# A change to a kernel

A Trainium2 kernel in raw Bass. Each change is traced through the code before it is run; then its result is given, and at the end why.

## The inputs

The reference program's inputs, by name, type and shape:

~~~text
x: float32 [50000, 256]
src: int32 [25000]
dst: int32 [25000]
edge_weight: float32 [25000]
L0_gnn_W: float32 [256, 256]
L1_gnn_W1: float32 [256, 1024]
L1_gnn_b1: float32 [1024]
L1_gnn_gamma: float32 [1024]
L1_gnn_beta: float32 [1024]
L1_gnn_W2: float32 [1024, 256]
L1_gnn_b2: float32 [256]
~~~

## The kernel

This version passes the check below. Parts that the changes do not touch are left out, as marked.

~~~python
def gnn_program(nc, x, src, dst, edge_weight, W, W1, b1, gamma, beta, W2, b2, out):
    from contextlib import ExitStack
    import concourse.bass as bass
    from concourse import mybir
    F32, F32R, I32 = mybir.dt.float32, mybir.dt.float32r, mybir.dt.int32
    ALU = mybir.AluOpType
    ACT = mybir.ActivationFunctionType
    P = 128
    N, D = x.shape
    E = src.shape[0]
    HID = W1.shape[1]
    KB = D // P
    MB = HID // P
    EPS = 1e-5
    QUAD = 4
    COLS = -(-E // (P * QUAD)) * QUAD
    GROUPS = COLS // QUAD
    FULL_EDGE_ROWS = E // COLS
    LAST_EDGES = E - FULL_EDGE_ROWS * COLS
    assert FULL_EDGE_ROWS == P - 1
    EVEN_ROWS = FULL_EDGE_ROWS // 16 * 16
# ... lines 22 to 27 stand in the diff
    ROWS = 4
    CHUNK = P * ROWS
    FULL_CHUNKS = N // CHUNK
    TAIL_NODES = N - FULL_CHUNKS * CHUNK
    TAIL_ROWS = 3
    TAIL_P = TAIL_NODES // TAIL_ROWS
# ... lines 34 to 39 stand in the diff
    COPY_PIECES = 10
    COPY_PARTS = 2500
    assert N * D % (COPY_PIECES * COPY_PARTS) == 0
    x1_table = nc.dram_tensor("x1_table", (N + DUMP_ROWS, D), F32, kind="Internal").ap()
    agg_table = nc.dram_tensor("agg_table", (N + DUMP_ROWS, D), F32, kind="Internal").ap()
    hT_table = nc.dram_tensor("hT_table", (2, D, CHUNK), F32, kind="Internal").ap()
    def full_chunks(table):
        return table[0:FULL_CHUNKS * CHUNK, :].rearrange("(c p j) d -> c p (j d)", p=P, j=ROWS)
    def tail_chunk(table):
        return table[FULL_CHUNKS * CHUNK:N, :].rearrange("(p j) d -> p (j d)", j=TAIL_ROWS)
    with ExitStack() as ctx:
        def sb(name, shape, dt=F32):
            return ctx.enter_context(nc.sbuf_tensor(name, shape, dt))
        def sem(name):
            return ctx.enter_context(nc.semaphore(name))
# ... lines 55 to 57 left out
        zeros = sb("zeros", [P, ZERO_LEN])
        eps_col = sb("eps_col", [P, 1])
        before = sb("before", [P, P])
# ... lines 61 to 72 left out
        node_stats = [sb(f"node_stats{s}", [P, ROWS, 6]) for s in range(2)]
        chunk_moments = [sb(f"chunk_moments{s}", [P, ROWS, 2]) for s in range(2)]
        node_moments = sb("node_moments", [P, CHUNKS, ROWS, 2])
        norm_now = [sb(f"norm_now{s}", [P, 2, ROWS]) for s in range(2)]
# ... lines 77 to 87 left out
        def carve(arena, start, *shape):
            size = 1
            for n in shape:
                size *= n
            names = "abcd"[:len(shape)]
            flat = arena[:, start:start + size]
            tile = flat.rearrange(f"p ({' '.join(names)}) -> p {' '.join(names)}", **dict(zip(names, shape))) if len(shape) > 1 else flat
            return tile, start + size
        SLOT = QUAD * D
        LOADS = 4
        with ExitStack() as edge_stage:
            def edge_sb(name, shape, dt=F32):
                return edge_stage.enter_context(nc.sbuf_tensor(name, shape, dt))
            edge_tiles = edge_sb("edge_tiles", [P, (RING[1] + 5) * SLOT])
            edge_same = edge_sb("edge_same", [P, 2 * QUAD * QUAD * P + 2 * QUAD * P], F32R)
            edge_ring = edge_sb("edge_ring", [P, (RING[0] - RING[1]) * SLOT])
            edge_rows = edge_sb("edge_rows", [P, 4 * SLOT + 2 * KB * QUAD * P], F32R)
        BOTH_LAYERS = (RING[1] + 5) * SLOT + 2 * QUAD * QUAD * P + 2 * QUAD * P
        ring = [carve(edge_tiles, s * SLOT, QUAD, D)[0] for s in range(RING[1])]
        ring += [carve(edge_ring, s * SLOT, QUAD, D)[0] for s in range(RING[0] - RING[1])]
        EDGE_AT = RING[1] * SLOT
        normed = [carve(edge_tiles, EDGE_AT + s * SLOT, QUAD, D)[0] for s in range(2)]
        message = [carve(edge_tiles, EDGE_AT + (2 + s) * SLOT, QUAD, D)[0] for s in range(2)]
        targets_sb = [carve(edge_tiles, EDGE_AT + 4 * SLOT + s * QUAD * P, QUAD * P)[0] for s in range(2)]
        same = [carve(edge_same, s * QUAD * QUAD * P, QUAD, QUAD * P)[0] for s in range(2)]
        same_diagonal = [edge_same[:, s * QUAD * QUAD * P:][:, 0:QUAD * (QUAD + 1) * P].rearrange(
            "p (a x) -> p a x", a=QUAD)[:, :, 0:P] for s in range(2)]
        same_before = [carve(edge_same, 2 * QUAD * QUAD * P + s * QUAD * P, QUAD, P)[0] for s in range(2)]
        rows_hi = [carve(edge_rows, s * SLOT, QUAD, D)[0] for s in range(2)]
        rows_lo = [carve(edge_rows, (2 + s) * SLOT, QUAD, D)[0] for s in range(2)]
        summed_hi, summed_lo = (carve(edge_rows, 4 * SLOT + s * KB * QUAD * P, KB, QUAD * P)[0] for s in range(2))
        HT_SIZE = KB * CHUNK
        late_r = sb("late_r", [P, 4 * HT_SIZE + 8 * CHUNK], F32R)
        hT_hi = [carve(late_r, s * HT_SIZE, KB * CHUNK)[0] for s in range(2)]
# ... lines 122 to 128 stand in the diff
        h = [carve(late, (6 + s) * SLOT, ROWS, D)[0] for s in range(2)]
        gram0, at = carve(late, 8 * SLOT, 2 * D)
        gram1, at = carve(late, at, D + P)
        gram_sum, at = carve(late, at, D)
        mu_row, at = carve(late, at, D)
        cov = [carve(late, at + k * D, D)[0] for k in range(KB)]
        assert at + KB * D <= BOTH_LAYERS - (4 * HT_SIZE + 8 * CHUNK)
        x1_rows = sb("x1_rows", [P, LOADS * SLOT])
# ... lines 137 to 142 stand in the diff
        w2_hl = sb("w2_hl", [P, MB, 2, D], F32R)[:, :, :, :]
        node_std = sb("node_std", [P, CHUNKS, ROWS])
        node_rstd = sb("node_rstd", [P, CHUNKS, ROWS])
        node_shift = sb("node_shift", [P, CHUNKS, ROWS])
        hid = [sb(f"hid{s}", [P, CHUNK])[:, :] for s in range(2)]
        h_turned = [sb(f"h_turned{s}", [P, SLOT]) for s in range(2)]
        hT_f = [sb(f"hT_f{s}", [P, KB * CHUNK]) for s in range(2)]
        SQUARE = 32
        BANDS = P // SQUARE
        CB = D // SQUARE
        out_sb = [zeros[:, s * ROWS * D:(s + 1) * ROWS * D].rearrange("p (j d) -> p j d", j=ROWS) for s in range(2)]
        ps_a = ctx.enter_context(nc.psum_tensor("ps_a", [P, 4, 512], F32))
        ps_b = ctx.enter_context(nc.psum_tensor("ps_b", [P, 4, 512], F32))
        counts = ps_a[:, 1, 0:QUAD * 2].rearrange("p (b t) -> p b t", t=2)[:, :, 0]
        ids_blank = sem("ids_blank")
# ... lines 158 to 165 left out
        agg_zeroed = sem("agg_zeroed")
# ... lines 167 to 170 left out
        pool_gate = sem("pool_gate")
        class Layer:
            def __init__(self, n):
                self.n = n
                self.gather_from = (x, x1_table)[n]
                self.scatter_to = (x1_table, agg_table)[n]
# ... lines 177 to 188 left out
                self.targets_spread = sem(f"targets_spread_L{n}")
                self.targets_ready = sem(f"targets_ready_L{n}")
                self.same_ready = sem(f"same_ready_L{n}")
                self.before_ready = sem(f"before_ready_L{n}")
                self.counted = sem(f"counted_L{n}")
                self.scatter_ready = sem(f"scatter_ready_L{n}")
                self.summed = sem(f"summed_L{n}")
                self.sums_hi_ready = sem(f"sums_hi_ready_L{n}")
                self.sums_lo_ready = sem(f"sums_lo_ready_L{n}")
                self.message_done = sem(f"message_done_L{n}")
                self.message_ready = sem(f"message_ready_L{n}")
                self.scattered = [sem(f"scattered_L{n}_{s}") for s in range(2)]
                self.retired = sem(f"retired_L{n}")
        layers = [Layer(0), Layer(1)]
        stats_loaded = [sem(f"stats_loaded{s}") for s in range(2)]
# ... lines 204 to 211 stand in the diff
        gram_h = sem("gram_h")
        gram_hi = sem("gram_hi")
        gram_lo = sem("gram_lo")
        gram_used = sem("gram_used")
        bn_pe = sem("bn_pe")
        bn_act = sem("bn_act")
        mu_ready = sem("mu_ready")
        bn_ready = sem("bn_ready")
        w12_split = sem("w12_split")
        main_loaded = [sem(f"main_loaded{s}") for s in range(LOADS)]
        ln_ready = sem("ln_ready")
        h_ready = sem("h_ready")
        turned_ready = sem("turned_ready")
        hT_stored = [sem(f"hT_stored{s}") for s in range(2)]
        hT_loaded = [sem(f"hT_loaded{s}") for s in range(2)]
# ... lines 227 to 239 left out
        class Turn:
            def __init__(self, i, per, base):
                self.i, self.per, self.base = i, per, base
            def __add__(self, d):
                return Turn(self.i, self.per, self.base + d)
            @property
            def n(self):
                return self.i * self.per + self.base if self.per else self.base
            def slot(self, slots):
                assert self.per % slots == 0
                return self.base % slots
            def use(self, slots):
                return self.i * (self.per // slots) + self.base // slots if self.per else self.base // slots
            def n_above(self, least):
                return self.per > 0 or self.base > least
            def below(self, end):
                return self.per > 0 or 0 <= self.base < end
        def turns(eng, total, head, tail, step, loop=None, per=AHEAD):
            for t in range(head):
                step(Turn(0, 0, t))
            passes = (total - head - tail) // per
            def body(i):
                for u in range(per):
                    step(Turn(i, per, head + u))
            if loop:
                loop(passes, body)
            else:
                with eng.Fori(0, passes) as i:
                    body(i)
            for t in range(head + passes * per, total):
                step(Turn(0, 0, t))
        assert LOADS == 4
        MAIN_PASSES = (CHUNKS - 1 - 3) // LOADS
        def shape_of(n):
            return (TAIL_P, TAIL_ROWS) if isinstance(n, int) and n == CHUNKS - 1 else (P, ROWS)
        def has(n, ahead):
            return not isinstance(n, int) or n + ahead < CHUNKS
# ... lines 277 to 280 left out
        def width(n):
            return shape_of(n)[1] * P
# ... lines 283 to 286 left out
        def main_schedule(eng, step, loop=None):
# ... lines 288 to 296 left out
            for n in range(MAIN_PASSES * LOADS + 1, CHUNKS):
                step(n, n % LOADS, n // LOADS)
        def chunk_schedule(eng, step, single=2):
            with eng.Fori(0, (CHUNKS - single) // 2) as i:
                step(2 * i, 0, i)
                step(2 * i + 1, 1, i)
            for c in range(CHUNKS - single, CHUNKS):
                step(c, c % 2, c // 2)
        def chunk_of(table, c):
            if isinstance(c, int) and c == CHUNKS - 1:
                return tail_chunk(table)
            return full_chunks(table)[bass.ds(c, 1), :, :].rearrange("c p e -> p (c e)")
        def tile_of(tile, c):
            p, j = shape_of(c)
            return tile[0:p, 0:j, :].rearrange("p j d -> p (j d)")
        @block.sync
        def _(sp):
            sp.sem_inc(out_retired, 2)
            def pieces(table):
                return table[0:N, :].rearrange("n d -> (n d)").rearrange("(i a e) -> i a e", i=COPY_PIECES, a=COPY_PARTS)
            def copy_piece(i):
                if i >= 2:
                    sp.wait_ge(x1_copied[i % 2], 16 * (i // 2))
                sp.dma_start(pieces(x1_table)[i], pieces(x)[i]).then_inc(x1_copied[i % 2], 16)
            copy_piece(0)
            copy_piece(1)
            sp.wait_ge(consts_ready, 1)
            for table in (x1_table, agg_table):
                sp.dma_start(table[N:N + DUMP_ROWS, :].rearrange("(p j) d -> p (j d)", p=P),
                             zeros[:, 0:QUAD * D]).then_inc(dump_zeroed, 16)
            for i in range(2, COPY_PIECES):
                copy_piece(i)
            agg_pieces = agg_table[0:N, :].rearrange("n d -> (n d)").rearrange("(i p e) -> i p e", i=ZERO_PIECES, p=P)
            def zero_piece(i):
                sp.wait_ge(layers[0].retired, i + AHEAD + 1)
                sp.dma_start(agg_pieces[bass.ds(i, 1), :, :].rearrange("i p e -> p (i e)"), zeros[:, :]).then_inc(agg_zeroed, 16)
            def load_w1():
                sp.dma_start(w1_f[:, :, :], W1.rearrange("(k p) n -> p k n", p=P)).then_inc(w12_loaded, 16)
            def load_w2():
                sp.dma_start(w2_f[:, :, :], W2.rearrange("(m p) n -> p m n", p=P)).then_inc(w12_loaded, 16)
            def load_vectors():
                sp.dma_start(b2_bc[:, :], b2.rearrange("(a n) -> a n", a=1).to_broadcast([P, D])).then_inc(w12_loaded, 16)
                with nc.allow_non_contiguous_dma(reason="three vectors of HID values, once"):
                    for i, v in enumerate((b1, gamma, beta)):
                        sp.dma_start(hid_vec[:, i, :], v.rearrange("(m p) -> p m", p=P)).then_inc(w12_loaded, 16)
            with sp.Fori(0, ZERO_PIECES) as i:
                zero_piece(i)
            load_vectors()
            sp.wait_ge(layers[0].retired, GROUPS + AHEAD)
            load_w1()
            load_w2()
            def load_stats(c, s, k):
                sp.wait_ge(stats_taken, c + 1)
                sp.dma_start(tile_of(x1_in[s], c), chunk_of(x1_table, c)).then_inc(stats_loaded[s], 16)
# ... lines 351 to 370 stand in the diff
                sp.dma_start(tile_of(agg_in[s], n), chunk_of(agg_table, n)).then_inc(main_loaded[s], 16)
            def turn_h(n, s, k):
                s2 = s % 2
                columns = width(n) // BANDS
                sp.wait_ge(turned_ready, n + 1)
                by_band = hT_table[s2].rearrange("(c e) t -> e c t", e=SQUARE)
                for a in range(BANDS):
                    rows = h_turned[s2][a * SQUARE:(a + 1) * SQUARE, :].rearrange("e (c t) -> e c t", c=CB)
                    sp.dma_start(by_band[:, :, a * columns:(a + 1) * columns], rows[:, :, 0:columns]).then_inc(hT_stored[s2], 16)
                sp.wait_ge(hT_stored[s2], 16 * BANDS * (turn_of(s, k) + 1))
                sp.dma_start(hT_f[s2][:, 0:KB * width(n)].rearrange("p (k t) -> p k t", k=KB),
                             hT_table[s2][:, 0:width(n)].rearrange("(k p) t -> p k t", p=P)).then_inc(hT_loaded[s2], 16)
            def load_and_store(n, s, k, load=True):
                sp.wait_ge(out_ready, n + 1)
                if load:
                    load_main(n + LOADS, s)
                sp.dma_start(chunk_of(out, n), tile_of(out_sb[s % 2], n)).then_inc(out_stored[s % 2], 16)
                sp.wait_ge(out_stored[s % 2], 16 * turn_of(s, k) + 16)
                sp.sem_inc(out_retired, 1)
# ... lines 390 to 395 left out
            STORE_PASSES = (CHUNKS - LOADS - 2) // LOADS
            with sp.Fori(0, STORE_PASSES) as i:
# ... lines 398 to 401 left out
            for n in range(STORE_PASSES * LOADS + 1, CHUNKS):
                here = n, n % LOADS, n // LOADS
                if n + 2 < CHUNKS:
                    turn_h(*following(*following(*here)))
                load_and_store(*here, load=n + LOADS < CHUNKS)
        @block.gpsimd
        def _(pool):
# ... lines 409 to 415 left out
            pool.memset(zeros[:, :], 0.0).then_inc(consts_ready, 1)
# ... lines 417 to 425 left out
            for l in layers:
                pool.sem_inc(l.retired, AHEAD)
            def gather(l, op):
                g, a = op // QUAD, op % QUAD
                if a == 0 and g >= l.ring:
                    pool.wait_ge(l.normed_ready, g - l.ring + 1)
                    pool.sem_inc(pool_gate, 1)
                pool.indirect_dma_start(ring[g % l.ring][:, a, :], None, l.gather_from,
                                        bass.IndirectOffsetOnAxis(ap=l.gather_ids[:, op:op + 1], axis=0)
# ... lines 435 to 438 left out
            def scatter(l, t):
                for a in range(QUAD):
                    pool.indirect_dma_start(l.scatter_to,
                                            bass.IndirectOffsetOnAxis(ap=scatter_now[t % AHEAD][:, a:a + 1], axis=0),
# ... lines 443 to 448 left out
            for l in layers:
# ... lines 450 to 452 left out
                    gather(l, op)
                if l.n == 0:
                    for s in range(2):
                        pool.wait_ge(x1_copied[s], 16 * COPY_PIECES // 2)
                    pool.wait_ge(dump_zeroed, 32)
                else:
                    pool.wait_ge(agg_zeroed, 16 * ZERO_PIECES)
                wait_message(l, 0)
                pool.sem_inc(pool_gate, 1)
                for t in range(GROUPS):
                    scatter(l, t)
                    if t < GROUPS - 1:
                        for op in range(gathers_before(l, t), gathers_before(l, t + 1)):
                            gather(l, op)
# ... lines 467 to 482 stand in the diff
                for p0, p1, cols in ((0, EVEN_ROWS, COLS), (EVEN_ROWS, FULL_EDGE_ROWS, COLS), (FULL_EDGE_ROWS, P, LAST_EDGES)):
                    act.dma_start(tile[p0:p1, 0:cols], ids[p0 * COLS:p0 * COLS + (p1 - p0) * cols].rearrange(
                        "(p c) -> p c", c=cols)).then_inc(loaded, 16)
            act.wait_ge(ids_blank, 1)
            load_edges(gather_ids[1], dst, dst_loaded)
            act.wait_ge(ids_blank, 2)
            load_edges(target_ids[0], src, info_loaded)
            load_edges(weights, edge_weight, info_loaded)
            act.dma_start(w_rows[:, :, :], W.rearrange("(b p) i -> p b i", p=P)).then_inc(w_loaded, 16)
            act.wait_ge(ids_blank, 3)
            load_edges(target_ids[1], dst, info_loaded)
            load_edges(gather_ids[0], src, src_loaded)
            act.wait_ge(wT_done, 1)
            act.activation(wT_hi[:, :, :].rearrange("p k o -> p (k o)"), ps_a[:, 0, 0:KB * D], ACT.Copy).then_inc(wT_ready, 1)
            for l in layers:
                act.sem_inc(l.message_ready, 2)
                act.sem_inc(l.targets_ready, 1)
            act.wait_ge(consts_ready, 2)
            def take_targets(l, t):
                s = t.slot(2)
                act.wait_ge(l.targets_spread, t.n + 1)
                act.wait_ge(l.same_ready, t.n + 1)
                act.activation(targets_sb[s], ps_a[:, 0, :], ACT.Copy).then_inc(l.targets_ready, 1)
            def std(l, t):
                s = t.slot(2)
                act.wait_ge(l.moments_ready, t.n + 1)
                act.activation(row_std[s][:, :], row_moments[s][:, :, 1], ACT.Sqrt, bias=eps_col[:, :]).then_inc(l.std_ready, 1)
            def norm(l, t):
                s = t.slot(2)
# ... lines 512 to 516 left out
                for a in range(QUAD):
                    ins = act.activation(normed[s][:, a, :], ring[t.slot(l.ring)][:, a, :], ACT.Relu,
                                         scale=row_norm[s][:, 0, a:a + 1], bias=row_norm[s][:, 1, a:a + 1])
                ins.then_inc(l.normed_ready, 1)
            def weigh(l, t):
                s = t.slot(2)
                act.wait_ge(l.normed_ready, t.n + 1)
                for a in range(QUAD):
                    act.activation(rows_hi[s][:, a, :], normed[s][:, a, :], ACT.Copy,
                                   scale=info_now[t.slot(AHEAD)][:, QUAD + a:QUAD + a + 1]).then_inc(l.rows_hi_ready, 1)
            def take_sums(l, t):
                for kb in range(KB):
                    act.wait_ge(l.summed, t.n * KB + kb + 1)
                    act.activation(summed_hi[:, kb, :], ps_a[:, 2 + kb, :], ACT.Copy).then_inc(l.sums_hi_ready, 1)
            def take_message(l, t):
                s = t.slot(2)
                act.wait_ge(l.message_done, t.n + 3)
                act.wait_ge(l.retired, t.n + AHEAD - 1)
                act.activation(message[s].rearrange("p (u a) d -> p u (a d)", u=2), ps_b[:, 2 * s:2 * s + 2, :],
                               ACT.Copy).then_inc(l.message_ready, 1)
            def edges(l, t):
                if (t + 1).below(GROUPS):
                    take_targets(l, t + 1)
                if (t + -1).below(GROUPS):
                    take_message(l, t + -1)
                if (t + 2).below(GROUPS):
                    std(l, t + 2)
                if l.n == 0 and t.below(GROUPS):
                    take_sums(l, t)
                if l.n == 0 and (t + 1).below(GROUPS):
                    weigh(l, t + 1)
                if (t + 2).below(GROUPS):
                    norm(l, t + 2)
            for l in layers:
                edges(l, Turn(0, 0, -2))
                edges(l, Turn(0, 0, -1))
                if l.n == 0:
                    for t in range(GROUPS + 1):
                        edges(l, Turn(0, 0, t))
                else:
                    turns(act, GROUPS + 1, 1, 3, lambda t: edges(l, t), per=l.ring)
            act.wait_ge(stats_done, CHUNKS)
            act.activation(node_std[:, :, :], node_moments[:, :, :, 1], ACT.Sqrt, bias=eps_col[:, :]).then_inc(node_std_ready, 1)
# ... lines 560 to 572 stand in the diff
                s = t.slot(2)
                if (t + 1).below(CHUNKS):
                    gram_norm(t + 1)
# ... lines 576 to 588 stand in the diff
                                         scale=norm_now[s % 2][0:p, 0, r:r + 1], bias=norm_now[s % 2][0:p, 1, r:r + 1])
                if half == 1:
# ... lines 591 to 597 stand in the diff
                columns = KB * width(n)
                act.wait_ge(hT_loaded[s % 2], 16 * (turn_of(s, k) + 1))
                act.activation(hT_hi[s % 2][:, 0:columns], hT_f[s % 2][:, 0:columns], ACT.Copy).then_inc(hT_hi_ready, 1)
            prepare(1, 1, 0, 0)
            prepare(1, 1, 0, 1)
            take_hT(0, 0, 0)
            act.wait_ge(bn_pe, 4)
            act.activation(bn_std[:, :], ps_b[:, 1, 0:MB], ACT.Sqrt, bias=eps_col[:, :]).then_inc(bn_act, 1)
            def main(n, s, k):
                w = width(n)
                if is_first(n):
                    act.wait_ge(bn_ready, 1)
                for m in range(MB):
                    act.wait_ge(up_done, MB * n + m + 1)
                    if m >= 2:
# ... lines 613 to 616 left out
                    act.activation(hid[m % 2][:, 0:w].rearrange("p (r a b) -> p r a b", a=BANDS, b=SQUARE), by_row, ACT.Relu,
# ... lines 618 to 621 left out
                    act.activation(hid_hi[m % 4][:, 0:w], hid[m % 2][:, 0:w], ACT.Copy).then_inc(hid_hi_ready, 1)
# ... lines 623 to 628 left out
        def _(dve):
# ... lines 630 to 639 left out
            def looped(count, per, body):
                start = chain.before + chain.n
                with dve.Fori(0, count) as i:
                    chain.before, chain.n = i * per + start, 0
                    body(i)
                    assert chain.n == per, chain.n
                chain.before, chain.n = start + count * per, 0
# ... lines 647 to 657 left out
            def pick_info(l, t):
                if t.n_above(1):
                    dve.wait_ge(l.scatter_ready, t.n + -1)
                dve.tensor_copy(info_now[t.slot(AHEAD)][:, :],
                                l.info[:, bass.ds(t.n, 1), :].rearrange("p g i -> p (g i)")).then_inc(l.info_ready, 1)
            def row_statistics(l, t):
                dve.wait_ge(l.gathered[t.slot(l.ring)], (t.use(l.ring) + 1) * (16 * QUAD))
                for a in range(QUAD):
                    ins = dve.bn_stats(row_stats[:, a, :], ring[t.slot(l.ring)][:, a, :])
                return chain.then(ins)
            def row_aggregates(l, t, number):
                chain.wait(number)
                if (t + 1).below(GROUPS):
                    pick_info(l, t + 1)
                for a in range(QUAD):
                    ins = dve.bn_aggr(row_moments[t.slot(2)][:, a, :], row_stats[:, a, :])
                ins.then_inc(l.moments_ready, 1)
            def row_rstd(l, t):
# ... lines 676 to 678 left out
                return chain.then(dve.reciprocal(row_norm[t.slot(2)][:, 0, :], row_std[t.slot(2)][:, :]))
            def row_shift(l, t, number):
                s = t.slot(2)
# ... lines 682 to 684 left out
            def compare(l, t):
                s, info = t.slot(2), info_now[t.slot(AHEAD)]
# ... lines 687 to 693 left out
            def compare_before(l, t):
                s = t.slot(2)
# ... lines 696 to 699 left out
            def weigh_low(l, t):
                s, info = t.slot(2), info_now[t.slot(AHEAD)]
# ... lines 702 to 710 left out
            def dump_shift(l, t):
                dve.wait_ge(l.counted, t.n + 3)
                return chain.then(dve.scalar_tensor_tensor(
                    shift[:, :], counts, 0.0, info_now[t.slot(AHEAD)][:, 2 * QUAD:3 * QUAD], ALU.is_gt, ALU.mult))
            def scatter_rows(l, t, number):
                chain.wait(number)
                dve.wait_ge(l.retired, t.n + 1)
                dve.tensor_tensor(scatter_now[t.slot(AHEAD)][:, :], shift[:, :], info_now[t.slot(AHEAD)][:, 0:QUAD],
                                  ALU.add).then_inc(l.scatter_ready, 1)
            def node_statistics(c, s, k):
                p, j = shape_of(c)
                dve.wait_ge(stats_loaded[s], 16 * k + 16)
                for r in range(j):
                    ins = dve.bn_stats(node_stats[s][0:p, r, :], x1_in[s][0:p, r, :])
                return chain.then(ins)
            def node_aggregates(c, s, number):
                p, j = shape_of(c)
                chain.wait(number)
                dve.sem_inc(stats_taken, 1)
# ... lines 730 to 732 left out
            def keep_aggregates(c, s, number):
                p, j = shape_of(c)
                chain.wait(number)
                dve.tensor_copy(node_moments[0:p, bass.ds(c, 1), 0:j, :].rearrange("p c j t -> p (c j t)"),
                                chunk_moments[s][0:p, 0:j, :].rearrange("p j t -> p (j t)")).then_inc(stats_done, 1)
            def edge_step(l, t):
                here, next1, next2 = (u.below(GROUPS) for u in (t, t + 1, t + 2))
# ... lines 740 to 776 left out
            dve.sem_inc(stats_taken, 2)
            dve.sem_inc(gram_h, LOADS)
            for l in layers:
                dve.sem_inc(l.same_ready, 2)
                dve.sem_inc(l.scatter_ready, 2)
            dve.sem_inc(gram_lo, 2)
# ... lines 783 to 789 left out
            for l in layers:
                if l.n == 1:
                    dve.wait_ge(layers[0].scatter_ready, GROUPS + 2)
                pick_info(l, Turn(0, 0, 0))
                if l.n == 1:
                    dve.wait_ge(layers[0].retired, GROUPS + AHEAD)
                edge_step(l, Turn(0, 0, -2))
                edge_step(l, Turn(0, 0, -1))
                SPLIT_AT = 8
                first = (1, SPLIT_AT)[l.n]
                for t in range(first):
                    edge_step(l, Turn(0, 0, t))
                if l.n == 1:
                    dve.wait_ge(w12_loaded, 16 * 6)
                    chain.then(dve.tensor_copy(w1_hi, w1_f))
                    chain.then(dve.tensor_copy(w2_hl[:, :, 0, :], w2_f))
                    chain.wait()
                    dve.tensor_tensor(w1_lo, w1_f, w1_hi.bitcast(F32), ALU.subtract)
                    dve.tensor_tensor(w2_hl[:, :, 1, :], w2_f, w2_hl[:, :, 0, :].bitcast(F32),
                                      ALU.subtract).then_inc(w12_split, 1)
                passes = (0, (GROUPS - first - (AHEAD + 2)) // l.ring)[l.n]
                def edge_pass(i):
                    for u in range(l.ring):
                        edge_step(l, Turn(i, l.ring, first + u))
                if passes:
                    looped(passes, l.ring * (EDGE + NODE * l.n), edge_pass)
                for t in range(first + passes * l.ring, GROUPS):
                    edge_step(l, Turn(0, 0, t))
            dve.wait_ge(node_std_ready, 1)
            chain.then(dve.reciprocal(node_rstd[:, :, :], node_std[:, :, :]))
            chain.wait()
            chain.then(dve.scalar_tensor_tensor(node_shift[:, :, :], node_moments[:, :, :, 0], -1.0, node_rstd[:, :, :],
                                                ALU.mult, ALU.mult))
            chain.wait()
# ... lines 824 to 831 stand in the diff
                dve.wait_ge(gram_last_row, t.n + 1)
                dve.wait_ge(gram_a_loaded[t.slot(LOADS)], t.use(LOADS) * 16 + 16)
# ... lines 834 to 847 stand in the diff
            pick_norm(0, 0)
            pick_norm(1, 1)
            def hT_low(n, s):
                columns = KB * width(n)
                dve.wait_ge(hT_hi_ready, n + 1)
                dve.tensor_tensor(hT_lo[s % 2][:, 0:columns], hT_f[s % 2][:, 0:columns], hT_hi[s % 2][:, 0:columns].bitcast(F32),
                                  ALU.subtract).then_inc(hT_lo_ready, 1)
            def add_agg(n, s, k):
                p, j = shape_of(n)
                dve.wait_ge(ln_ready, n + 1)
                dve.wait_ge(main_loaded[s], 32 * k + 32)
                by_square = h[s % 2].rearrange("p j d -> p (j d)").rearrange("p (c j e) -> p j c e", c=CB, e=SQUARE)
                dve.tensor_tensor(by_square[0:p, 0:j, :, :],
                                  relu_ln[s % 2][0:p, 0:j, :].rearrange("p j (c e) -> p j c e", e=SQUARE),
                                  agg_in[s][0:p, 0:j, :].rearrange("p j (c e) -> p j c e", e=SQUARE), ALU.add).then_inc(h_ready, 1)
            def turn_squares(n, s, k):
                dve.wait_ge(h_ready, n + 1)
# ... lines 865 to 871 stand in the diff
                                     ALU.add).then_inc(bn_act, 1)
            dve.wait_ge(bn_act, 2)
            chain.then(dve.tensor_tensor(cov[0][:, :], gram0[:, 0:D], gram0[:, D:2 * D], ALU.add))
            chain.then(dve.tensor_tensor(cov[1][:, P:D], gram1[:, 0:P], gram1[:, D:D + P], ALU.add))
            add_agg(0, 0, 0)
            dve.wait_ge(bn_pe, 1)
            chain.wait()
            dve.tensor_scalar(mu_col[:, :], ps_b[:, 3, 0:KB], 1.0 / P, None, ALU.mult).then_inc(mu_ready, 1)
            chain.then(dve.tensor_tensor(cov[0][:, :], cov[0][:, :], ps_b[:, 0, 0:D], ALU.add))
            chain.then(dve.tensor_tensor(cov[1][:, P:D], cov[1][:, P:D], ps_b[:, 0, D:D + P], ALU.add))
            chain.wait()
            chain.then(dve.scalar_tensor_tensor(cov[0][:, :], cov[0][:, :], 1.0 / N, ps_b[:, 1, 0:D], ALU.mult, ALU.subtract))
            chain.then(dve.scalar_tensor_tensor(cov[1][:, P:D], cov[1][:, P:D], 1.0 / N, ps_b[:, 1, D + P:2 * D], ALU.mult,
                                                ALU.subtract))
# ... lines 886 to 909 left out
            def read_down(n, s):
                p, j = shape_of(n)
# ... lines 912 to 923 left out
            def finish(n, s):
                p, j = shape_of(n)
                dve.wait_ge(down_read, 2 * n + 2)
                dve.scalar_tensor_tensor(out_sb[s % 2][0:p, 0:j, :], out_sb[s % 2][0:p, 0:j, :], 0.0, x1_in[s][0:p, 0:j, :],
                                         ALU.max, ALU.add).then_inc(out_ready, 1)
            def main(n, s, k):
# ... lines 930 to 933 left out
                for m in range(MB):
# ... lines 935 to 942 left out
                        finish(n - 1, (s - 1) % LOADS)
                    if m == 4 and has(n, 3):
                        pick_norm(n + 3, (s + 1) % 2)
                    if m == 6 and has(n, 1):
                        hT_low(n + 1, s + 1)
                    if m == 7 and has(n, 2):
                        add_agg(*following(*following(n, s, k)))
            add_agg(1, 1, 0)
            pick_norm(2, 0)
            main_schedule(dve, main, loop=lambda passes, body: looped(passes, 2 * LOADS, body))
            read_down(CHUNKS - 1, (CHUNKS - 1) % 2)
            finish(CHUNKS - 1, (CHUNKS - 1) % LOADS)
        @block.tensor
        def _(pe):
# ... lines 957 to 963 stand in the diff
                for o in range(KB):
                    ins = pe.transpose(ps_a[:, 0, k * D + o * P:k * D + (o + 1) * P], w_rows[:, o, k * P:(k + 1) * P], ident[:, :])
            ins.then_inc(wT_done, 1)
            pe.wait_ge(wT_ready, 2)
            def spread(l, t):
                pe.wait_ge(l.info_ready, t.n + 1)
                pe.wait_ge(l.targets_ready, t.n + 1)
                for b in range(QUAD):
                    ins = pe.transpose(ps_a[:, 0, b * P:(b + 1) * P],
                                       info_now[t.slot(AHEAD)][:, b:b + 1].to_broadcast([P, P]), ident[:, :])
                ins.then_inc(l.targets_spread, 1)
            def sum_rows(l, t):
                s = t.slot(2)
                pe.wait_ge(l.same_ready, t.n + 3)
# ... lines 978 to 984 left out
            def count(l, t):
                s = t.slot(2)
# ... lines 987 to 994 left out
            def multiply(l, t):
                s = t.slot(2)
# ... lines 997 to 1005 left out
            def sum_messages(l, t):
                s = t.slot(2)
# ... lines 1008 to 1014 left out
                                        start=(a == 0), stop=(a == QUAD - 1))
                ins.then_inc(l.message_done, 1)
            def edges(l, t):
                if l.n == 0:
                    sum_rows(l, t)
                else:
                    count(l, t)
                    sum_messages(l, t)
                if (t + 2).below(GROUPS):
                    spread(l, t + 2)
                if l.n == 0:
                    count(l, t)
                    multiply(l, t)
            for l in layers:
                spread(l, Turn(0, 0, 0))
# ... lines 1030 to 1036 stand in the diff
                    last = not t.per and t.n == CHUNKS - 1 and r == j - 1
                    both = gram_in[s][0:p, r, :, :].rearrange("p t d -> p (t d)")
                    pe.matmul(ps_a[:, 0, :], both[:, 0:P], both, start=first, stop=last)
                    pe.matmul(ps_a[:, 1, 0:D + P], both[:, P:D], both[:, P:2 * D], start=first, stop=last)
                    ins = pe.matmul(ps_a[:, 2, :], ones_r[0:p, :], both, start=first, stop=last)
                ins.then_inc(gram_used, 1)
            turns(pe, CHUNKS, 2, 4, gram)
            pe.wait_ge(bn_act, 2)
            pe.transpose(ps_b[:, 0, 0:P], gram0[:, D:D + P], ident[:, :])
            pe.transpose(ps_b[:, 0, P:D], gram1[:, P:D], ident[:, :])
            pe.transpose(ps_b[:, 0, D:D + P], gram1[:, D:D + P], ident[:, :])
            for k in range(KB):
                pe.matmul(ps_b[:, 1, k * D:(k + 1) * D], mu_row[0:1, k * P:(k + 1) * P], mu_row[0:1, :], start=True, stop=True)
            for k in range(KB):
                ins = pe.matmul(ps_b[:, 3, k:k + 1], mu_row[:, k * P:(k + 1) * P], ones[:, 0:1], start=True, stop=True)
# ... lines 1052 to 1078 left out
            def down(n, m, half=None):
                p, j = shape_of(n)
# ... lines 1081 to 1096 left out
            pe.wait_ge(w12_split, 1)
# ... lines 1098 to 1109 left out
            down(CHUNKS - 1, MB - 2)
            down(CHUNKS - 1, MB - 1, half=0)
            down(CHUNKS - 1, MB - 1, half=1)
# ... lines 1113 to 1128 left out
~~~

## The check

Each version is built for the chip and then run in the instruction-level simulator with its race detector on. The run must end, and the outputs must be finite and agree with the reference within bounds. A version can fail by a data race, a semaphore race, a deadlock, NaN or inf, wrong values, a read of memory that it has not written, or a refusal by the build. The simulator fills memory that was never written with NaN and refuses most reads of bytes that still belong to an earlier tile.

## Change 1, to the kernel above

~~~diff
--- before.py
+++ after.py
@@ -22,6 +22,7 @@
     LOAD_PARTS = 16 * 3
     DUMP_ROWS = P * QUAD
     AHEAD = 4
+    GRAM_X = 8
     RING = (27, 8)
     LEAD = (29, 8)
     SPREAD = GROUPS - 4
@@ -34,6 +35,7 @@
     assert TAIL_P * TAIL_ROWS == TAIL_NODES and TAIL_P <= P and TAIL_P % 16 == 0
     CHUNKS = FULL_CHUNKS + 1
     assert CHUNKS == 2 * GROUPS
+    GRAM_SLOTS = 4
     ZERO_PIECES = 40
     ZERO_LEN = N * D // ZERO_PIECES // P
     assert ZERO_PIECES * P * ZERO_LEN == N * D and ZERO_LEN >= DUMP_ROWS * D // P and ZERO_PIECES + AHEAD + 1 <= GROUPS
@@ -122,7 +124,7 @@
         hT_lo = [carve(late_r, (2 + s) * HT_SIZE, KB * CHUNK)[0] for s in range(2)]
         hid_hi = [carve(late_r, 4 * HT_SIZE + m * CHUNK, CHUNK)[0] for m in range(4)]
         hid_lo = [carve(late_r, 4 * HT_SIZE + (4 + m) * CHUNK, CHUNK)[0] for m in range(4)]
-        gram_in = [carve(late_r, s * ROWS * 2 * D, ROWS, 2, D)[0] for s in range(2)]
+        gram_in = [carve(late_r, s * ROWS * 2 * D, ROWS, 2, D)[0] for s in range(GRAM_SLOTS)]
         late = sb("late", [P, BOTH_LAYERS - (4 * HT_SIZE + 8 * CHUNK)])
         agg_in = [carve(late, s * SLOT, ROWS, D)[0] for s in range(LOADS)]
         relu_ln = [carve(late, (4 + s) * SLOT, ROWS, D)[0] for s in range(2)]
@@ -137,6 +139,7 @@
         x1_in = [carve(x1_rows, s * SLOT, ROWS, D)[0] for s in range(LOADS)]
         w1_f = sb("w1_f", [P, KB, HID])[:, :, :]
         w2_f = sb("w2_f", [P, MB, D])[:, :, :]
+        gram_x = x1_in + [carve(tile, s * SLOT, ROWS, D)[0] for tile in (zeros[:, :], w2_f.rearrange("p m d -> p (m d)")) for s in range(2)]
         w1_cov = w2_f.rearrange("p m d -> p (m d)").rearrange("p (k n) -> p k n", k=KB)
         w1_hi = sb("w1_hi", [P, KB, HID], F32R)[:, :, :]
         w1_lo = sb("w1_lo", [P, KB, HID], F32R)[:, :, :]
@@ -204,8 +207,10 @@
         stats_taken = sem("stats_taken")
         stats_done = sem("stats_done")
         node_std_ready = sem("node_std_ready")
-        gram_x_loaded = [sem(f"gram_x_loaded{s}") for s in range(LOADS)]
+        gram_x_loaded = [sem(f"gram_x_loaded{s}") for s in range(GRAM_X)]
         gram_a_loaded = [sem(f"gram_a_loaded{s}") for s in range(LOADS)]
+        node_norm_ready = sem("node_norm_ready")
+        gram_picked = sem("gram_picked")
         norm_picked = sem("norm_picked")
         gram_relu = sem("gram_relu")
         gram_last_row = sem("gram_last_row")
@@ -351,20 +356,23 @@
             chunk_schedule(sp, load_stats)
             sp.wait_ge(stats_taken, CHUNKS + 2)
             def load_gram_x(t):
-                s = t.slot(LOADS)
-                sp.dma_start(tile_of(x1_in[s], t.n), chunk_of(x1_table, t.n)).then_inc(gram_x_loaded[s], 16)
+                s = t.slot(GRAM_X)
+                sp.dma_start(tile_of(gram_x[s], t.n), chunk_of(x1_table, t.n)).then_inc(gram_x_loaded[s], 16)
             def load_gram_agg(t):
                 s = t.slot(LOADS)
                 sp.dma_start(tile_of(agg_in[s], t.n), chunk_of(agg_table, t.n)).then_inc(gram_a_loaded[s], 16)
             def load_gram(t):
                 if t.n_above(LOADS - 1):
                     sp.wait_ge(gram_h, t.n + 1)
-                    load_gram_x(t)
+                    if (t + LOADS).below(CHUNKS):
+                        load_gram_x(t + LOADS)
                 load_gram_agg(t)
-            for c in range(LOADS):
+            sp.wait_ge(agg_zeroed, 16 * ZERO_PIECES)
+            sp.wait_ge(w12_split, 1)
+            for c in range(GRAM_X):
                 load_gram_x(Turn(0, 0, c))
             sp.wait_ge(layers[1].retired, GROUPS + AHEAD)
-            turns(sp, CHUNKS, LOADS, 4, load_gram)
+            turns(sp, CHUNKS, LOADS, 6, load_gram, per=GRAM_X)
             sp.wait_ge(gram_h, CHUNKS + LOADS)
             def load_main(n, s):
                 sp.dma_start(tile_of(x1_in[s], n), chunk_of(x1_table, n)).then_inc(main_loaded[s], 16)
@@ -467,16 +475,28 @@
                         wait_message(l, t + 1)
                     pool.wait_ge(l.scattered[t % 2], (t // 2 + 1) * (16 * QUAD))
                     pool.sem_inc(l.retired, 1)
+            def gram_pick(t):
+                s = t.slot(2)
+                pool.tensor_copy(norm_now[s][:, 0, :], node_rstd[:, bass.ds(t.n, 1), :].rearrange("p c j -> p (c j)"))
+                pool.tensor_copy(norm_now[s][:, 1, :], node_shift[:, bass.ds(t.n, 1), :].rearrange("p c j -> p (c j)")).then_inc(gram_picked, 1)
             def gram_norm(t):
                 s, (p, j) = t.slot(2), shape_of(t.n)
                 r = j - 1
-                pool.wait_ge(norm_picked, t.n + 1)
-                pool.wait_ge(gram_x_loaded[t.slot(LOADS)], t.use(LOADS) * 16 + 16)
+                pool.wait_ge(gram_picked, t.n + 1)
+                pool.wait_ge(gram_x_loaded[t.slot(GRAM_X)], t.use(GRAM_X) * 16 + 16)
                 pool.wait_ge(gram_h, t.n + LOADS - 1)
                 pool.sem_inc(pool_gate, 1)
-                pool.tensor_scalar(relu_ln[s][0:p, r, :], x1_in[t.slot(LOADS)][0:p, r, :], norm_now[s][0:p, 0, r:r + 1],
+                pool.tensor_scalar(relu_ln[s][0:p, r, :], gram_x[t.slot(GRAM_X)][0:p, r, :], norm_now[s][0:p, 0, r:r + 1],
                                    norm_now[s][0:p, 1, r:r + 1], ALU.mult, ALU.add).then_inc(gram_last_row, 1)
-            turns(pool, CHUNKS, 0, 4, gram_norm)
+                if (t + 2).below(CHUNKS):
+                    pool.wait_ge(gram_relu, t.n + 1)
+                    pool.wait_ge(gram_last_row, t.n + 1)
+                    pool.sem_inc(pool_gate, 1)
+                    gram_pick(t + 2)
+            pool.wait_ge(node_norm_ready, 1)
+            gram_pick(Turn(0, 0, 0))
+            gram_pick(Turn(0, 0, 1))
+            turns(pool, CHUNKS, 0, 4, gram_norm, per=GRAM_X)
         @block.scalar
         def _(act):
             def load_edges(tile, ids, loaded):
@@ -560,13 +580,13 @@
             def relu_norm(c, s, load):
                 p, j = shape_of(c)
                 for r in range(j - 1):
-                    ins = act.activation(relu_ln[s][0:p, r, :], x1_in[load][0:p, r, :], ACT.Relu,
+                    ins = act.activation(relu_ln[s][0:p, r, :], gram_x[load][0:p, r, :], ACT.Relu,
                                          scale=norm_now[s][0:p, 0, r:r + 1], bias=norm_now[s][0:p, 1, r:r + 1])
                 return ins
             def gram_norm(t):
-                s = t.slot(LOADS)
-                act.wait_ge(norm_picked, t.n + 1)
-                act.wait_ge(gram_x_loaded[s], t.use(LOADS) * 16 + 16)
+                s = t.slot(GRAM_X)
+                act.wait_ge(gram_picked, t.n + 1)
+                act.wait_ge(gram_x_loaded[s], t.use(GRAM_X) * 16 + 16)
                 act.wait_ge(gram_h, t.n + LOADS - 1)
                 relu_norm(t.n, t.slot(2), s).then_inc(gram_relu, 1)
             def gram(t):
@@ -576,13 +596,13 @@
                 act.wait_ge(gram_h, t.n + LOADS + 1)
                 act.wait_ge(gram_used, t.n + 1)
                 p, j = shape_of(t.n)
-                act.activation(gram_in[s][0:p, 0:j, 0, :], h[s][0:p, 0:j, :], ACT.Copy).then_inc(gram_hi, 1)
+                act.activation(gram_in[t.slot(GRAM_SLOTS)][0:p, 0:j, 0, :], h[s][0:p, 0:j, :], ACT.Copy).then_inc(gram_hi, 1)
             gram_norm(Turn(0, 0, 0))
-            turns(act, CHUNKS, 0, 4, gram)
+            turns(act, CHUNKS, 0, 4, gram, per=GRAM_X)
             def prepare(n, s, k, half):
                 p, j = shape_of(n)
                 if half == 0:
-                    act.wait_ge(norm_picked, CHUNKS + n + 1)
+                    act.wait_ge(norm_picked, n + 1)
                     act.wait_ge(main_loaded[s], 32 * k + 32)
                 for r in halves(j)[half]:
                     ins = act.activation(relu_ln[s % 2][0:p, r, :], x1_in[s][0:p, r, :], ACT.Relu,
@@ -591,7 +611,7 @@
                     ins.then_inc(ln_ready, 1)
             prepare(0, 0, 0, 0)
             prepare(0, 0, 0, 1)
-            act.wait_ge(gram_used, CHUNKS + 2)
+            act.wait_ge(gram_used, CHUNKS + GRAM_SLOTS)
             act.activation(gram0[:, :], ps_a[:, 0, :], ACT.Copy)
             act.activation(gram1[:, :], ps_a[:, 1, 0:D + P], ACT.Copy).then_inc(bn_act, 1)
             def take_hT(n, s, k):
@@ -824,8 +844,7 @@
             def pick_norm(c, s):
                 dve.tensor_copy(norm_now[s][:, 0, :], node_rstd[:, bass.ds(c, 1), :].rearrange("p c j -> p (c j)"))
                 dve.tensor_copy(norm_now[s][:, 1, :], node_shift[:, bass.ds(c, 1), :].rearrange("p c j -> p (c j)")).then_inc(norm_picked, 1)
-            pick_norm(0, 0)
-            pick_norm(1, 1)
+            dve.sem_inc(node_norm_ready, 1)
             def gram_add(t):
                 s, p, j = t.slot(2), *shape_of(t.n)
                 dve.wait_ge(gram_relu, t.n + 1)
@@ -834,14 +853,12 @@
                 dve.wait_ge(gram_lo, t.n + 1)
                 dve.scalar_tensor_tensor(h[s][0:p, 0:j, :], relu_ln[s][0:p, 0:j, :], 0.0, agg_in[t.slot(LOADS)][0:p, 0:j, :],
                                          ALU.max, ALU.add).then_inc(gram_h, 1)
-                if (t + 2).below(CHUNKS):
-                    pick_norm(t.n + 2, s)
             def gram(t):
                 s, p, j = t.slot(2), *shape_of(t.n)
                 if (t + 1).below(CHUNKS):
                     gram_add(t + 1)
                 dve.wait_ge(gram_hi, t.n + 1)
-                dve.tensor_tensor(gram_in[s][0:p, 0:j, 1, :], h[s][0:p, 0:j, :], gram_in[s][0:p, 0:j, 0, :].bitcast(F32),
+                dve.tensor_tensor(gram_in[t.slot(GRAM_SLOTS)][0:p, 0:j, 1, :], h[s][0:p, 0:j, :], gram_in[t.slot(GRAM_SLOTS)][0:p, 0:j, 0, :].bitcast(F32),
                                   ALU.subtract).then_inc(gram_lo, 1)
             gram_add(Turn(0, 0, 0))
             turns(dve, CHUNKS, 0, 4, gram)
@@ -865,7 +882,7 @@
                 if not (isinstance(n, int) and n < 2):
                     dve.wait_ge(hT_stored[s % 2], 16 * BANDS * turn_of(s, k))
                 dve.transpose(h_turned[s % 2][:, :], h[s % 2].rearrange("p j d -> p (j d)")).then_inc(turned_ready, 1)
-            dve.wait_ge(gram_used, CHUNKS + 2)
+            dve.wait_ge(gram_used, CHUNKS + GRAM_SLOTS)
             chain.then(dve.tensor_scalar(gram_sum[:, :], ps_a[:, 2, 0:D], 1.0 / N, None, ALU.mult))
             chain.wait()
             dve.scalar_tensor_tensor(mu_row[:, :], ps_a[:, 2, D:2 * D], 1.0 / N, gram_sum[:, :], ALU.mult,
@@ -957,7 +974,7 @@
             for l in layers:
                 pe.sem_inc(l.message_done, 2)
                 pe.sem_inc(l.counted, 2)
-            pe.sem_inc(gram_used, 2)
+            pe.sem_inc(gram_used, GRAM_SLOTS)
             pe.wait_ge(consts_ready, 3)
             pe.wait_ge(w_loaded, 16)
             for k in range(KB):
@@ -1030,7 +1047,7 @@
                 spread(l, Turn(0, 0, 1))
                 turns(pe, GROUPS, 1, 2, lambda t: edges(l, t))
             def gram(t):
-                s, p, j = t.slot(2), *shape_of(t.n)
+                s, p, j = t.slot(GRAM_SLOTS), *shape_of(t.n)
                 pe.wait_ge(gram_lo, t.n + 3)
                 for r in range(j):
                     first = not t.per and t.n == 0 and r == 0
~~~

### Trace

1. The hunks, in order.
- `GRAM_X = 8` and `GRAM_SLOTS = 4`: ring depths.
- `gram_in`: 2 to 4 slots in `late_r`.
- `gram_x`: four `x1_in` slots, two in `zeros`, two in `w2_f`.
- Semaphores: eight `gram_x_loaded`, plus `node_norm_ready` and `gram_picked`.
- Sync: x loads run eight ahead, with waits on `agg_zeroed` and `w12_split`, and `per=GRAM_X`.
- Pool: `gram_pick` writes `norm_now` during the gram stage.
- Scalar: reads `gram_x`, waits `gram_picked`, writes `gram_in[t.slot(GRAM_SLOTS)]`; `prepare` waits `n + 1`.
- Vector: gram-stage `pick_norm` calls go, `node_norm_ready` comes, `gram_in` is indexed by 4.
- Tensor: `gram_used` is primed with 4, slot 4.

2. Bounds of the carved tiles. `KB` is 2 (`cov[1]`, `gram1` of D + P), so D = 256, SLOT = 1024, CHUNK = 512 and HT_SIZE = 1024. `late_r` holds 4*1024 + 8*512 = 8192 elements. One gram slot is 4*2*256 = 2048, so four slots end at exactly 8192. The two `zeros` slots span 2048 elements, the same span `out_sb` already carves. Vector tests `m == 7`, so MB is 8 or more and `w2_f` has at least 2048 elements. All fit, and no SBUF is added.

3. Do early x loads overwrite live `zeros`? The zeroing DMAs read it and increment `agg_zeroed` by 16 each. `sp.wait_ge(agg_zeroed, 16 * ZERO_PIECES)` needs all 40. The two dump DMAs also read it; pool waits `dump_zeroed` 32 before the layer 0 scatters, and sync has already waited for `layers[0].retired` at GROUPS + AHEAD. Both readers are closed. The later owner, `out_sb`, is written in the main stage, after vector has waited `gram_relu` and `gram_last_row` for every chunk.

4. Do they overwrite live `w2_f`? Vector reads it in the copy to `w2_hl[:, :, 0, :]` and the subtract carrying `.then_inc(w12_split, 1)`. The copy is closed by `chain.wait()`, the subtract by its own increment, and `sp.wait_ge(w12_split, 1)` covers both. The W2 load itself is ordered through `w12_loaded`. Does the new wait close a cycle? Vector splits after eight layer 1 edge steps and needs six loads that sync issued earlier; those steps also take stats loads that sync has issued before this wait. No cycle. `w1_cov`, the other alias, is a post-gram tile; its writing lines are left out.

5. Sync schedule by hand. Eight loads fill chunks 0 to 7. Head t = 0..3: `n_above(3)` is false, so only agg is loaded. At t = 4 the wait is `gram_h` 5; the priming is 4, so `gram_add` of chunk 0 is done, and x chunk 8 goes into slot 0 while agg 4 goes into slot 0. `gram_add(0)` itself waited for both relu parts of chunk 0, hence slot 0 is free. Loop trip i, u: t = 8i + 4 + u; t + 4 has base 8 + u, slot u, n = 8i + 8 + u, which agrees. With passes = (CHUNKS - 10)//8, the largest looped t + 4 is at most CHUNKS - 3, so the short chunk never falls in a loop. It is loaded at unrolled t = CHUNKS - 5, and the last four t skip by `below`.

6. Consumers of the x ring. Scalar and pool use `use(GRAM_X) * 16 + 16`. Chunk 8 reached as t + 1 from u = 7 has base 8, so slot 0 and use i + 1: the wait is 32 on semaphore 0 at i = 0. Each semaphore has one DMA in flight, since the reload follows consumption. With tail 4, scalar's t + 1 in the loop is at most CHUNKS - 4.

7. `norm_now` under its new writer. Pool waits `node_norm_ready`, which vector raises after `chain.wait()` on the reciprocal and on `node_shift`, so both sources are complete. Picks 0 and 1 bring `gram_picked` to 2; `gram_norm(0)` needs 1. The increment rides the second of two copies. Could the first be unfinished? Each Q7 core handles its own 16 partitions in order, and completion needs all eight, as the Trainium skill states for GPSIMD. The consumer on pool also waits on the semaphore, which the same skill page demands across cores. `pick(t+2)` waits `gram_relu` and `gram_last_row` at t + 1: both readers of that slot are done. The operands are SBUF copies, legal on pool.

8. The handover back to vector. `pick_norm(0, 0)` after the gram writes `norm_now[0]`. Pool's last picks precede its last `gram_norm`, whose `gram_last_row` vector awaited. `norm_picked` now counts only main-stage picks: 1, then 2, then 3 for chunk 2, so `norm_picked, n + 1` fits. The old CHUNKS offset matched CHUNKS gram picks, all removed.

9. The `gram_in` ring. Scalar at t waits `gram_used` t + 1; primed with 4, this means chunk t - 4 has been multiplied. At t = 0..3 it passes at once; at t = 4 it needs 5, chunk 0 done. Vector writes half 1 after `gram_hi` t + 1. Tensor waits `gram_lo` t + 3 against priming 2, so chunk t is complete. Tensor's turn base 2 + u with per 4 gives slot (2 + u)%4, equal to n%4. The final waits at CHUNKS + 4 mean all CHUNKS matmul groups.

10. Aliases of slots 2 and 3. They lie over elements 4096 to 8191, formerly ring slots 4 to 7 of the edge stage and later `hid_hi` and `hid_lo`. Scalar's writes come after `gram_picked`, behind pool's final layer 1 retirement and `node_norm_ready`. Ring DMAs and readers are finished there. Printed `hid_hi` writes follow scalar's `gram_used` wait of CHUNKS + 4.

11. Could `relu_ln` now be written too early? Slots 4 and 5 of `late` cover `targets_sb` and part of `same`. Vector's reads end before `node_norm_ready`; tensor's reads end before `message_done`, which scalar awaited in `take_message`, and pool follows through `wait_message` and retirement. Closed.

12. Circular waits in steady state. `gram_norm(t)` on both engines needs `gram_add(t-2)`; `gram_add(t+1)` needs the low half of t - 1; that needs the high half of t - 1 and matmul t - 5. Pool's pick of t + 2 needs scalar's relu t, which needs the pick of t. Every edge points to an earlier chunk or earlier stage. No loop forms.

13. Forecast: no fault met. The riskiest access is the x load into `zeros` and `w2_f` during layer 1, closed by `sp.wait_ge(agg_zeroed, 16 * ZERO_PIECES)` and `sp.wait_ge(w12_split, 1)`. The residue of doubt is the left-out lines that might touch those tiles.

Verdict before the run: it passes the check (chance of passing: 80 in 100).

### Result

The version passed the check. It also gave the right result on a Trainium2 chip.

## Why change 1 passed

A near version failed with a semaphore race:

~~~text
SemaphoreRace: Pool (I-3411) increments semaphore 210:norm_picked from 2 to 3 and is not ordered after Activation (I-13353)'s wait for it >= 2, which can be met by DVE (I-9850) (incremented it to 2) and also by this update: on hardware the wait may pass after either.
~~~

From that version to this one (the hunks that bear on the fault; 2 others are left out):

~~~diff
--- before.py
+++ after.py
@@ -210,4 +210,6 @@
         gram_x_loaded = [sem(f"gram_x_loaded{s}") for s in range(GRAM_X)]
         gram_a_loaded = [sem(f"gram_a_loaded{s}") for s in range(LOADS)]
+        node_norm_ready = sem("node_norm_ready")
+        gram_picked = sem("gram_picked")
         norm_picked = sem("norm_picked")
         gram_relu = sem("gram_relu")
@@ -474,8 +476,12 @@
                     pool.wait_ge(l.scattered[t % 2], (t // 2 + 1) * (16 * QUAD))
                     pool.sem_inc(l.retired, 1)
+            def gram_pick(t):
+                s = t.slot(2)
+                pool.tensor_copy(norm_now[s][:, 0, :], node_rstd[:, bass.ds(t.n, 1), :].rearrange("p c j -> p (c j)"))
+                pool.tensor_copy(norm_now[s][:, 1, :], node_shift[:, bass.ds(t.n, 1), :].rearrange("p c j -> p (c j)")).then_inc(gram_picked, 1)
             def gram_norm(t):
                 s, (p, j) = t.slot(2), shape_of(t.n)
                 r = j - 1
-                pool.wait_ge(norm_picked, t.n + 1)
+                pool.wait_ge(gram_picked, t.n + 1)
                 pool.wait_ge(gram_x_loaded[t.slot(GRAM_X)], t.use(GRAM_X) * 16 + 16)
                 pool.wait_ge(gram_h, t.n + LOADS - 1)
@@ -487,6 +493,8 @@
                     pool.wait_ge(gram_last_row, t.n + 1)
                     pool.sem_inc(pool_gate, 1)
-                    pool.tensor_copy(norm_now[s][:, 0, :], node_rstd[:, bass.ds(t.n + 2, 1), :].rearrange("p c j -> p (c j)"))
-                    pool.tensor_copy(norm_now[s][:, 1, :], node_shift[:, bass.ds(t.n + 2, 1), :].rearrange("p c j -> p (c j)")).then_inc(norm_picked, 1)
+                    gram_pick(t + 2)
+            pool.wait_ge(node_norm_ready, 1)
+            gram_pick(Turn(0, 0, 0))
+            gram_pick(Turn(0, 0, 1))
             turns(pool, CHUNKS, 0, 4, gram_norm, per=GRAM_X)
         @block.scalar
@@ -578,5 +586,5 @@
             def gram_norm(t):
                 s = t.slot(GRAM_X)
-                act.wait_ge(norm_picked, t.n + 1)
+                act.wait_ge(gram_picked, t.n + 1)
                 act.wait_ge(gram_x_loaded[s], t.use(GRAM_X) * 16 + 16)
                 act.wait_ge(gram_h, t.n + LOADS - 1)
@@ -837,6 +845,5 @@
                 dve.tensor_copy(norm_now[s][:, 0, :], node_rstd[:, bass.ds(c, 1), :].rearrange("p c j -> p (c j)"))
                 dve.tensor_copy(norm_now[s][:, 1, :], node_shift[:, bass.ds(c, 1), :].rearrange("p c j -> p (c j)")).then_inc(norm_picked, 1)
-            pick_norm(0, 0)
-            pick_norm(1, 1)
+            dve.sem_inc(node_norm_ready, 1)
             def gram_add(t):
                 s, p, j = t.slot(2), *shape_of(t.n)
~~~

The easiest place to break was the count that announces `norm_now`. In the near version `norm_picked` had two incrementers. Vector's `pick_norm(0, 0)` and `pick_norm(1, 1)` raised it to 2, and Pool's copy for chunk 2 raised it to 3. Pool held that copy only behind `gram_relu` and `gram_last_row` of chunk 0. Scalar's `act.wait_ge(norm_picked, t.n + 1)` for chunk 1 (likely Activation I-13353, which waits for 2) was not ordered before it. Nor was Pool's increment ordered after Vector's increment to 2, since both chunk 0 signals need `norm_picked` only at 1. DVE I-9850 or Pool I-3411 could therefore meet the wait.

The rule comes from the message: an increment by another engine that can also meet a wait must be ordered after that wait, or after the increments that the wait counted.

Here `gram_pick(Turn(0, 0, 0))` and `gram_pick(Turn(0, 0, 1))` move to Pool, so each `gram_picked` increment comes from Pool in queue order. Vector only signals `dve.sem_inc(node_norm_ready, 1)`, after `chain.wait()` on its sources. `norm_picked` keeps Vector alone and counts only the main-stage picks, hence `act.wait_ge(norm_picked, n + 1)` without the CHUNKS offset. Buffer reuse is still gated: chunk t + 2 is picked only after both readers of chunk t signalled. The run on the chip gave the right result.

The trace in hindsight. Steps 7 and 8 come closest: they count `gram_picked` and `norm_picked` and show that reuse of `norm_now` is gated. Neither asks which engines increment each semaphore, so the risk shown by the near version was never tested as such.

Step 4 is false in "after eight layer 1 edge steps": the two calls at -2 and -1 precede the eight, making ten.

These recounted numbers hold: 8192 elements (step 2), the wait of 32 (step 6) and the last looped load at CHUNKS - 3 (step 5). Step 4 partly rests on left-out lines of `edge_step`, and step 11 on those of `compare`. The pass settles the closing doubt about hidden touches of `zeros` and `w2_f` for this run.

To carry over. When a producer's work moves from one engine to another, list every engine that increments the announcing semaphore. If two do, check that each later increment is ordered, for every wait it could also meet, after that wait or after the increments that the wait counts; gating the buffer's reuse does not show that.
